# A change to a kernel

A Trainium2 kernel in raw Bass. Each change is traced through the code before it is run; then its result is given, and at the end why.

## The inputs

From the reference program:

~~~python
kernel_name = 'mk_seq_postln_d1_jaxref_r4_92fd38'
_drawn_inputs = setup_inputs
def setup_inputs(seed: int=0):
    np.random.seed(seed)
    _w = jnp.asarray
    def _L0_attn_setup():
        import jax, jax.numpy as jnp
        import numpy as np
        EMBED_DIM = 256
        PROJ_DIM = 64
        key = jax.random.key(seed)
        kx, kq, kk = jax.random.split(key, 3)
        x = jax.random.normal(kx, (8, 1024, EMBED_DIM), dtype=jnp.float32)
        scale = 1.0 / PROJ_DIM ** 0.5
        q_proj = jax.random.normal(kq, (EMBED_DIM, PROJ_DIM), dtype=jnp.float32) * scale
        k_proj = jax.random.normal(kk, (EMBED_DIM, PROJ_DIM), dtype=jnp.float32) * scale
        return {'x': x, 'q_proj': q_proj, 'k_proj': k_proj}
    _L0_attn_in = _L0_attn_setup()
    def _L0_ffn_setup():
        import jax, jax.numpy as jnp
        import numpy as np
        B, S, D, H, E, F, K = (2, 256, 256, 16, 8, 1024, 2)
        EPS = 1e-05
        def _layernorm(x, g, b):
            mu = jnp.mean(x, axis=-1, keepdims=True)
            var = jnp.mean(jnp.square(x - mu), axis=-1, keepdims=True)
            return (x - mu) * jax.lax.rsqrt(var + EPS) * g + b
        key = jax.random.key(seed)
        ks = jax.random.split(key, 12)
        w = lambda k, shape: jax.random.normal(k, shape, dtype=jnp.float32) * 0.02
        return {'x': jax.random.normal(ks[0], (B, S, D), dtype=jnp.float32), 'ln1_g': jnp.ones((D,), jnp.float32), 'ln1_b': jnp.zeros((D,), jnp.float32), 'ln2_g': jnp.ones((D,), jnp.float32), 'ln2_b': jnp.zeros((D,), jnp.float32), 'Wq': w(ks[1], (D, D)), 'Wk': w(ks[2], (D, D)), 'Wv': w(ks[3], (D, D)), 'Wo': w(ks[4], (D, D)), 'Wg': w(ks[5], (D, E)), 'W1': w(ks[6], (E, D, F)), 'b1': jnp.zeros((E, F), jnp.float32), 'W2': w(ks[7], (E, F, D)), 'b2': jnp.zeros((E, D), jnp.float32)}
    _L0_ffn_in = _L0_ffn_setup()
    _d = {'L0_attn_x': _L0_attn_in['x'], 'L0_attn_q_proj': _L0_attn_in['q_proj'], 'L0_attn_k_proj': _L0_attn_in['k_proj'], 'L0_ffn_ln1_g': _L0_ffn_in['ln1_g'], 'L0_ffn_ln1_b': _L0_ffn_in['ln1_b'], 'L0_ffn_ln2_g': _L0_ffn_in['ln2_g'], 'L0_ffn_ln2_b': _L0_ffn_in['ln2_b'], 'L0_ffn_Wq': _L0_ffn_in['Wq'], 'L0_ffn_Wk': _L0_ffn_in['Wk'], 'L0_ffn_Wv': _L0_ffn_in['Wv'], 'L0_ffn_Wo': _L0_ffn_in['Wo'], 'L0_ffn_Wg': _L0_ffn_in['Wg'], 'L0_ffn_W1': _L0_ffn_in['W1'], 'L0_ffn_b1': _L0_ffn_in['b1'], 'L0_ffn_W2': _L0_ffn_in['W2'], 'L0_ffn_b2': _L0_ffn_in['b2']}
    _x0 = _d['L0_attn_x']
    _d['L0_attn_x'] = jax.random.normal(jax.random.fold_in(jax.random.key(seed), 1), (1, 4096, 256), dtype=_x0.dtype)
    del _x0
    return _d
def setup_inputs(seed=0):
    import zlib
    import numpy as np
    out = dict(_drawn_inputs(seed))
    spreads = {'L0_ffn_ln1_g': (1.0, 0.6),
     'L0_ffn_ln1_b': (0.0, 0.8),
     'L0_ffn_ln2_g': (1.0, 0.6),
     'L0_ffn_ln2_b': (0.0, 0.409),
     'L0_ffn_b1': (0.0, 0.618),
     'L0_ffn_b2': (0.0, 0.1)}
    factors = {'L0_ffn_Wq': 8.0, 'L0_ffn_Wk': 8.0}
    for name, (base, spread) in spreads.items():
        noise = np.random.default_rng([zlib.crc32(name.encode()), seed]).standard_normal(out[name].shape)
        drawn = base * np.exp(spread * noise) if base else spread * noise
        out[name] = jnp.asarray(drawn.astype(out[name].dtype))
    for name, factor in factors.items():
        out[name] = (out[name] * factor).astype(out[name].dtype)
    return out
~~~

## The kernel

This version passes the check below. Parts that the changes do not touch are left out, as marked.

~~~python
import concourse.bass as bass
from concourse import mybir
from concourse.alu_op_type import AluOpType as ALU
from contextlib import ExitStack
F32 = mybir.dt.float32
F32R = mybir.dt.float32r
BF16 = mybir.dt.bfloat16
F16 = mybir.dt.float16
U32 = mybir.dt.uint32
I32 = mybir.dt.int32
ACT = mybir.ActivationFunctionType
AX = mybir.AxisListType
ds = bass.ds
P = 128
TOKENS, D = 4096, 256
HALVES = D // P
TILES = TOKENS // P
CHUNK = 512
CHUNKS = TOKENS // CHUNK
TPC = CHUNK // P
PROJ = 64
HEADS, DH = 16, 16
# ... lines 23 to 35 left out
O_COLS = DH + 1
HALF = CHUNK // 2
SIDE = TOKENS // 2
UNITS = SIDE // P
KCH = SIDE // CHUNK
PAIR = 2 * CHUNKS
RING = HEADS * CHUNKS
Q_BUFS = 4
LEAD = 2
SQ = 32
# ... lines 46 to 49 left out
VISITS = ((0, 0, CHUNK),) + tuple((p, lo, lo + HALF) for p in range(1, UNITS // 2) for lo in (0, HALF))
SLOTS = tuple(range(10, 25))
COPY_SLOT, TURN_SLOT = 8, 10
RELU_PAIRS = (1, 3)
FINISH_SLOTS = (0, 2)
RING_BLOCKS = 2 * UNITS + 1
TURN_BLOCK = 2 * TURN_SLOT + 2
# ... lines 57 to 61 left out
    return max(n for n, (pair, lo, hi) in enumerate(VISITS) if pair == t // 2)
class Chain:
    def __init__(self, eng, sem):
        self.eng, self.sem, self.base, self.n = eng, sem, 0, 0
    def enter(self, it, per):
        self.outer, self.per, self.before = self.base, per, self.n
        self.base, self.n = self.base + self.n + it * per, 0
    def leave(self, rounds):
        assert self.n == self.per, (self.n, self.per)
        self.base, self.n = self.outer, self.before + self.per * rounds
# ... lines 72 to 76 left out
def linear_attention(nc, dram, keep):
    with ExitStack() as ctx:
        def sb(name, shape, dt=F32):
            return ctx.enter_context(nc.sbuf_tensor(name, shape, dt))
        def ps(name, shape, dt=F32):
            return ctx.enter_context(nc.psum_tensor(name, shape, dt))
        def sem(name):
            return ctx.enter_context(nc.semaphore(name))
        x_all, v_all, ident = keep["x_all"], keep["v_all"], keep["ident"]
# ... lines 86 to 134 left out
        block = ctx.enter_context(nc.Block())
        def per_chunk(eng, body):
            with eng.Fori(0, CHUNKS // 2 - 1) as it:
                for b in range(2):
                    body(eng.snap(it * 2 + b), b, True)
# ... lines 140 to 142 left out
        def _(sp):
            sp.dma_start(proj_q[:, :, :], dram["q_proj"].rearrange("(j p) e -> p j e", p=P)).then_inc(proj_in, 16)
            sp.dma_start(proj_k[:, :, :], dram["k_proj"].rearrange("(j p) e -> p j e", p=P)).then_inc(proj_in, 16)
            with sp.Fori(0, CHUNKS // 2) as it:
                for b in range(2):
                    c = it * 2 + b
                    sp.wait_ge(x_in_free, c + 1)
                    sp.dma_start(x_in[:, b, :, :], x_chunks[ds(c, 1), :, :, :].rearrange("a p t d -> (a p) t d")
# ... lines 151 to 156 left out
            sp.sem_inc(parts_free, 2)
            with sp.Fori(0, CHUNKS // 2) as it:
                for b in range(2):
                    c = it * 2 + b
                    for s in range(2):
                        sp.wait_ge(low_ready, c * 5 + (s + 6))
                        dst = dram["qs"][:, P * s:P * s + P, ds(c * CHUNK, CHUNK)]
                        sp.dma_start(dst.rearrange("n p t -> p n t"), parts[:, b, s, :, :].bitcast(F32)
                                     ).then_inc(parts_out[b], 16)
                    for s in range(2):
                        sp.wait_ge(low_ready, c * 5 + (s + 8))
                        for n in range(PARTS):
                            dst = dram["ks"][n, P * s:P * s + P, :, ds(c * HALF, HALF)]
# ... lines 170 to 172 left out
                    for j in range(HALVES):
                        dst = dram["kd"][:, P * j:P * j + P, ds(c * HALF, HALF)]
# ... lines 175 to 177 left out
                    sp.sem_inc(parts_free, 1)
# ... lines 179 to 182 left out
        def _(pool):
            nc.gpsimd.memset(ident[:, :], 0.0).then_inc(consts_set, 1)
            nc.gpsimd.memset(kv[:, :], 0.0).then_inc(consts_set, 1)
            pool.wait_ge(consts_set, 2)
            nc.gpsimd.affine_select(out=ident[:, :], in_=ident[:, :], compare_op=ALU.not_equal, fill=1.0,
# ... lines 188 to 192 left out
        def _(pe):
            pe.sem_inc(x_in_free, 2)
            pe.wait_ge(consts_set, 4)
            pe.wait_ge(proj_in, 32)
            def turn_x(c, b):
                pe.wait_ge(x_in_full[b], (c + (2 - b)) * 8)
                for j in range(HALVES):
                    for t in range(TPC):
                        last = nc.tensor.transpose(tr_ps[:, j, P * t:P * t + P], x_in[:, b, t, P * j:P * j + P],
                                                   ident[:, :])
                last.then_inc(xT_in_psum, 1)
            def features(c, b, more):
# ... lines 205 to 213 left out
                if more:
# ... lines 215 to 221 left out
                pe.sem_inc(x_in_free, 1)
            turn_x(0, 0)
            per_chunk(pe, features)
            with pe.Fori(0, CHUNKS // 2) as it:
# ... lines 226 to 235 left out
            def turn(c, b):
                pe.wait_ge(hn_ready, c + 1)
                for j in range(HALVES):
                    for t in range(TPC):
                        last = nc.tensor.transpose(tr_ps[:, j, P * t:P * t + P], hn[:, b, t, P * j:P * j + P], ident[:, :])
                last.then_inc(hnT_in_psum, 1)
            def project(c, b, more):
# ... lines 243 to 250 left out
                for t in range(TPC):
# ... lines 252 to 256 left out
                    if t == 1 and more:
                        turn(c + 1, 1 - b)
            turn(0, 0)
            per_chunk(pe, project)
        @block.scalar
        def _(act):
            act.preload_act_table(ACT.Exp)
            with act.Fori(0, CHUNKS // 2) as it:
                for b in range(2):
# ... lines 266 to 271 left out
                    nc.scalar.activation(q_feat[:, ds(c * CHUNK, CHUNK)], qf_ps, ACT.Exp).then_inc(feat_ready, 1)
            act.wait_ge(feat_ready, 2 * CHUNKS)
            act.sem_inc(num_in_psum, 2)
            with act.Fori(0, CHUNKS // 2) as it:
                for b in range(2):
                    c = it * 2 + b
                    act.wait_ge(num_in_psum, c + 1)
                    nc.scalar.activation(q_here[:, b, :], q_feat[:, ds(c * CHUNK, CHUNK)], ACT.Copy
# ... lines 280 to 286 left out
            act.sem_inc(v_copied, 2)
# ... lines 288 to 292 left out
            def split(c, b, more):
                act.wait_ge(parts_free, c + 1)
                for s in range(4):
                    act.wait_ge(qk_in_psum, c * 4 + (s + 1))
                    nc.scalar.activation(parts[:, b, s, 0, :], qk_ps[:, s, :], ACT.Copy,
                                         scale=(DH ** -0.5 if s < 2 else 1.0)).then_inc(high_ready, 1)
                act.wait_ge(diff_ready, c + 1)
                nc.scalar.activation(parts[:, b, 4, 0, :], k_diff[:, :, :], ACT.Copy).then_inc(high_ready, 1)
                if more:
                    gain_and_bias(c + 1, 1 - b)
                for n in range(2):
                    act.wait_ge(v_in_psum, c * 2 + (n + 1))
                    nc.scalar.activation(v_all[:, ds(c * TPC + 2 * n, 2), :], v_ps[:, 2 * n:2 * n + 2, :],
# ... lines 306 to 309 left out
        def _(dve):
            ch = Chain(dve, dve_chain)
            dve.wait_ge(consts_set, 4)
            with dve.Fori(0, CHUNKS) as c:
                dve.wait_ge(kv_in_psum, c + 1)
                nc.vector.tensor_tensor(kv[:, 0:D], kv[:, 0:D], kv_ps, ALU.add).then_inc(kv_added, 1)
                dve.wait_ge(kv_added, c + 1)
            dve.wait_ge(x_all_full, 16)
            dve.sem_inc(y_ready, 2 * TPC)
            def tile(c, t):
                return x_all[:, ds(c * TPC + t, 1), :].rearrange("p a d -> p (a d)")
            def keep_rows(c):
# ... lines 322 to 325 left out
                ch.inc(nc.vector.tensor_scalar(stats[:, ds(c * TPC * 6, TPC * 6)], stats_here[:, :], 1.0, None, ALU.mult))
                ch.inc(nc.vector.tensor_scalar(x_all[:, ds(c * TPC, TPC), :], y_here[:, :, :], 1.0, None, ALU.mult))
                ch.wait()
            def reciprocal_std(n):
# ... lines 330 to 332 left out
                nc.vector.tensor_scalar(std[:, :], mean_var[:, :, 1], EPS, None, ALU.add).then_inc(var_ready, 1)
# ... lines 334 to 336 left out
            with dve.Fori(0, CHUNKS // 2) as it:
                ch.enter(it, 2 * (2 + 2 * TPC + 2))
                for b in range(2):
                    c = it * 2 + b
                    dve.wait_ge(num_in_psum, c + 3)
                    ch.inc(nc.vector.tensor_scalar(z[:, :], num_ps[:, b, :, D], Z_EPS, None, ALU.add))
# ... lines 343 to 345 left out
                    for t in range(TPC):
                        ch.inc(nc.vector.scalar_tensor_tensor(y_here[:, t, :], num_ps[:, b, t, 0:D], z[:, t:t + 1],
                                                              tile(c, t), ALU.mult, ALU.add))
                    keep_rows(c)
                    dve.sem_inc(y_ready, TPC)
                ch.leave(CHUNKS // 2)
            reciprocal_std(0)
            with dve.Fori(0, CHUNKS) as c:
                ch.enter(c, 2 * TPC + 2)
                for t in range(TPC):
                    ch.inc(nc.vector.tensor_scalar(
                        y_here[:, t, :], tile(c, t), mean_var[:, ds(c * TPC + t, 1), 0], rstd[:, ds(c * TPC + t, 1)],
                        ALU.subtract, ALU.mult))
# ... lines 359 to 361 left out
            dve.sem_inc(x1_ready, 1)
            dve.sem_inc(low_ready, 5)
            def normalize(c, b):
                for t in range(TPC):
                    last = nc.vector.tensor_scalar(
                        hn[:, b, t, :], tile(c, t), mean_var[:, ds(c * TPC + t, 1), 0], rstd[:, ds(c * TPC + t, 1)],
                        ALU.subtract, ALU.mult)
                last.then_inc(hn_ready, 1)
            def split(c, b, more):
                for s in range(4):
                    if s == 2:
                        dve.wait_ge(high_ready, c * 5 + 4)
                        nc.vector.tensor_scalar(k_diff[:, :, :], qk_ps[:, 2:4, HALF:CHUNK], 1.0, None, ALU.mult
# ... lines 375 to 379 left out
                    nc.vector.scalar_tensor_tensor(parts[:, b, s, 1, :], qk_ps[:, s, :], DH ** -0.5 if s < 2 else 1.0,
                                                   parts[:, b, s, 0, :].bitcast(F32), ALU.mult, ALU.subtract
# ... lines 382 to 386 left out
                if more:
                    normalize(c + 1, 1 - b)
            normalize(0, 0)
            per_chunk(dve, split)
def softmax_attention(nc, dram, keep):
    with ExitStack() as ctx:
        def sb(name, shape, dt=F32):
            return ctx.enter_context(nc.sbuf_tensor(name, shape, dt))
        def ps(name, shape, dt=F32):
            return ctx.enter_context(nc.psum_tensor(name, shape, dt))
        def sem(name):
            return ctx.enter_context(nc.semaphore(name))
        v_all, ident = keep["v_all"], keep["ident"]
        q_stage = sb("q_stage", [TOP_ROW + AROWS, Q_BUFS * CHUNK], F32R)
# ... lines 401 to 407 stand in the diff
        excess = sb("excess", [P, CHUNK])
        unit_max = sb("unit_max", [P, 2, TPC, 2 * KCH])
        tile_max = sb("tile_max", [P, TPC])
# ... lines 411 to 422 stand in the diff
        m_done, m_read, excess_ready = sem("m_done"), sem("m_read"), sem("excess_ready")
# ... lines 424 to 432 stand in the diff
            def load_head(h, par):
                for side, at in ((0, 0), (1, TOP_ROW)):
                    for n, part in enumerate(K_PARTS):
                        sp.dma_start(k_ring[at + DH * n:at + DH * n + DH, ds(par, 1), :].bitcast(F32).rearrange("r a k -> r (a k)"),
                                     dram["ks"][part, ds(h * DH, DH), side, :]).then_inc(head_in, 16)
                for n, part in enumerate(K_PARTS):
                    sp.dma_start(kd_ring[DH * n:DH * n + DH, ds(par, 1), :].bitcast(F32).rearrange("r a k -> r (a k)"),
                                 dram["kd"][part, ds(h * DH, DH), :]).then_inc(head_in, 16)
            def load_q(h, qc, buf):
                for at in (0, TOP_ROW):
                    for n, part in enumerate(Q_PARTS):
                        sp.dma_start(q_stage[at + DH * n:at + DH * n + DH, ds(buf * CHUNK, CHUNK)].bitcast(F32),
                                     dram["qs"][part, ds(h * DH, DH), ds(qc * CHUNK, CHUNK)]).then_inc(q_in, 16)
            def rows(n, buf):
                sp.wait_ge(max_ready, n + 1)
                for at in (0, TOP_ROW):
                    for r in range(MROWS):
                        row = q_stage[at + SROWS + r:at + SROWS + r + 1, ds(buf * CHUNK, CHUNK)].bitcast(F32)
# ... lines 451 to 469 stand in the diff
                    n = qc + LEAD + 1
                    load_q(sp.snap(h + n // CHUNKS), n % CHUNKS, n % Q_BUFS)
                if ahead:
# ... lines 473 to 507 stand in the diff
                pool.sem_inc(v_ready, 1)
            def split_max(n):
                pool.wait_ge(max_ready, n)
                pool.wait_ge(tile_max_done, n + 1)
                nc.gpsimd.tensor_tensor(neg_max[:, :], no_max[:, :], tile_max[:, :], ALU.subtract).then_inc(max_split, 1)
                nc.gpsimd.tensor_tensor(max_parts[:, 0, 0:TPC], no_max[:, :], tile_max[:, :], ALU.subtract).then_inc(max_split, 1)
# ... lines 514 to 522 stand in the diff
            pool.wait_ge(tile_max_done, 1)
            nc.gpsimd.tensor_tensor(neg_max[:, :], no_max[:, :], tile_max[:, :], ALU.subtract).then_inc(max_split, 1)
            nc.gpsimd.tensor_tensor(max_parts[:, 0, 0:TPC], no_max[:, :], tile_max[:, :], ALU.subtract).then_inc(max_split, 1)
# ... lines 526 to 532 stand in the diff
                    h = pair * 2 + par
# ... lines 534 to 546 stand in the diff
                    pe.wait_ge(head_in, (it * 2 + (c // CHUNKS + 1)) * HEAD_DMAS)
            def max_pair(it, c, t):
                par, buf = c % PAIR // CHUNKS, c % Q_BUFS
                col = buf * CHUNK + P * (t // KCH)
                key = CHUNK * (t % KCH)
                for k, at in enumerate((0, TOP_ROW)):
                    b = block_of(t, k)
                    past = [r for r in RELU_PAIRS if block_of(r, 0) in (b - 3, b - 3 + RING_BLOCKS)]
                    if past and c * RING_BLOCKS + b > 2:
                        done = sum(r < t for r in RELU_PAIRS)
                        pe.wait_ge(excess_ready, it * (PAIR * len(RELU_PAIRS)) + (c * len(RELU_PAIRS) + done))
                    elif c * RING_BLOCKS + b > 2:
                        pe.wait_ge(m_read, it * (PAIR * RING_BLOCKS) + (c * RING_BLOCKS + b - 2))
                    ring = kd_ring if k == 0 and t in RELU_PAIRS else k_ring
                    nc.tensor.matmul(m_ps[:, b % 3, :], q_stage[at:at + SROWS, col:col + P],
                                     ring[at:at + SROWS, par, key:key + CHUNK], start=True, stop=True).then_inc(m_done, 1)
            def scores(it, c, t):
                par, buf = c % PAIR // CHUNKS, c % Q_BUFS
                if c * UNITS + t > 1:
                    pe.wait_ge(exp_done, it * (PAIR * UNITS) + (c * UNITS + t - 1))
                for k, at in enumerate((0, TOP_ROW)):
                    last = nc.tensor.matmul(s_ps[:, t % 2, k, :], k_ring[at:at + AROWS, par, P * t:P * t + P],
                                            q_stage[at:at + AROWS, buf * CHUNK:buf * CHUNK + CHUNK], start=True, stop=True)
                last.then_inc(s_done, 1)
            def values(it, c, visit):
                par, i = c % PAIR // CHUNKS, it * PAIR + c
                if visit == 0 and c > 0:
                    pe.wait_ge(o_copied, i)
                if visit == 0 and c % CHUNKS == 0:
                    pe.wait_ge(v_ready, it * 2 + (c // CHUNKS + 1))
                pair, lo, hi = VISITS[visit]
                for t in (2 * pair, 2 * pair + 1):
                    for k in range(2):
                        at = SQ * (2 * (t % 2) + k)
                        last = nc.tensor.matmul(o_ps[at:at + SQ, lo:hi], v_here[:, par, first_tile(t) + 2 * k, :],
# ... lines 582 to 594 stand in the diff
                pe.wait_ge(rows_in, (it * PAIR + (c + 1)) * ROW_DMAS)
                for t in range(UNITS):
                    scores(it, c, t)
                    if ahead:
                        max_pair(it, c + LEAD, t)
                    for visit, slot in enumerate(SLOTS):
                        if slot == t:
# ... lines 602 to 609 stand in the diff
                    max_pair(0, n, t)
            chunk(0, 0, True)
            for it in range(HEADS // 2 - 1):
                for c in range(1, PAIR + 1):
                    chunk(it, c, True)
            for c in range(1, PAIR):
                chunk(HEADS // 2 - 1, c, c + LEAD < PAIR)
            pe.wait_ge(exp_done, RING * UNITS)
# ... lines 618 to 624 stand in the diff
            def excess_pair(n, t):
                act.wait_ge(m_done, n * (2 * UNITS) + (2 * t + 1))
# ... lines 627 to 632 stand in the diff
                    if ahead and t in RELU_PAIRS:
                        excess_pair(i + LEAD, t)
                    act.wait_ge(s_done, i * UNITS + (t + 1))
                    if not first:
                        act.wait_ge(pv_done, i * len(VISITS) + (visit_of(t) + 1 - len(VISITS)))
                    nc.scalar.activation(probs[:, t, :, :], s_ps[:, t % 2, :, :], ACT.Exp).then_inc(exp_done, 1)
                    if t == COPY_SLOT and not first:
                        copy_o(i)
            for n in range(LEAD):
                for t in RELU_PAIRS:
                    excess_pair(n, t)
            chunk(0, True, first=True)
            with act.Fori(1, RING - LEAD) as i:
                chunk(i, True)
            for i in range(RING - LEAD, RING):
                chunk(i, False)
            copy_o(RING)
        @block.vector
        def _(dve):
            nc.vector.memset(unit_max[:, :, :, :], LEAST).then_inc(unit_set, 1)
            nc.vector.memset(no_max[:, :], 0.0).then_inc(unit_set, 1)
            nc.vector.memset(max_parts[:, :, :].bitcast(F32), 0.0).then_inc(unit_set, 1)
            dve.wait_ge(unit_set, 3)
            def pair(n, t, b, skip):
                qt, j = t // KCH, t % KCH
                if t in RELU_PAIRS:
                    dve.wait_ge(excess_ready, n * len(RELU_PAIRS) + (RELU_PAIRS.index(t) + 1))
                    dve.wait_ge(m_done, n * (2 * UNITS) + (2 * t + 2))
                    dve.sem_inc(dve_passed, 1)
                    nc.vector.tensor_tensor_reduce(excess[:, :], m_ps[:, block_of(t, 1) % 3, :], excess[:, :], 1.0, LEAST,
                                                   ALU.add, ALU.max, unit_max[:, b, qt, 2 * j:2 * j + 1]
                                                   ).then_inc(m_read, 2 + skip)
                    return
                for k in range(2):
# ... lines 667 to 678 stand in the diff
                    nc.vector.tensor_reduce(tile_max[:, :], unit_max[:, b, :, :], AX.X, ALU.max).then_inc(tile_max_done, 1)
                if step == 1:
# ... lines 681 to 714 stand in the diff
    ch.wait()
    nc.vector.tensor_scalar(std[:, :], mean_var[:, :, 1], EPS, None, ALU.add).then_inc(var_ready, 1)
    dve.wait_ge(std_ready, n + 1)
    ch.inc(nc.vector.reciprocal(rstd[:, :], std[:, :]))
    ch.wait()
def output_projection(nc, dram, keep):
    with ExitStack() as ctx:
        def sb(name, shape, dt=F32):
            return ctx.enter_context(nc.sbuf_tensor(name, shape, dt))
        def sem(name):
            return ctx.enter_context(nc.semaphore(name))
        x1, x2, ident = keep["x_all"], keep["v_all"], keep["ident"]
# ... lines 727 to 732 left out
        of_head = sb("of_head", [P, CHUNKS, HEADS, DH])
        banks = ctx.enter_context(nc.psum_tensor("banks_o", [P, 8, CHUNK], F32))
# ... lines 735 to 741 left out
        block = ctx.enter_context(nc.Block())
        @block.sync
        def _(sp):
            sp.dma_start(z_in[:, :], dram["z"]).then_inc(z_full, 16)
            sp.dma_start(w_o[:, :, :], dram["Wo"].rearrange("(j p) e -> p j e", p=P)).then_inc(wo_in, 16)
            for c in range(CHUNKS):
                if c >= 2:
                    sp.wait_ge(chunk_in[c % 2], c // 2 * 48)
                for j in range(HALVES):
                    src = dram["ctx"][c, HEADS // 2 * j:HEADS // 2 * j + HEADS // 2, :, :]
# ... lines 752 to 754 left out
        def _(act):
            act.preload_act_table(ACT.Copy)
            for c in range(CHUNKS):
                nc.scalar.activation(of_head[:, c, :, :],
                                     ident[:, c:HEADS * CHUNKS:CHUNKS].unsqueeze(2).to_broadcast([P, HEADS, DH]), ACT.Copy
                                     ).then_inc(picks_made, 1)
        @block.tensor
        def _(pe):
            def spread(c):
# ... lines 764 to 768 left out
                for j in range(HALVES):
                    heads = of_head[:, c, HEADS // 2 * j:HEADS // 2 * j + HEADS // 2, :].rearrange("p h d -> p (h d)")
# ... lines 771 to 786 left out
        def _(pool):
            for c in range(CHUNKS):
                pool.wait_ge(x2_ready, c + 1)
                own = slice(TPC * c, TPC * c + TPC)
                nc.gpsimd.tensor_tensor(x1[:, own, :], x1[:, own, :], x2[:, own, :], ALU.add).then_inc(x1_added, 1)
        @block.vector
        def _(dve):
            dve.wait_ge(z_full, 16)
            nc.vector.reciprocal(z_inv[:, :], z_in[:, :]).then_inc(z_ready, 1)
            def scale(c):
# ... lines 797 to 800 left out
                for j in range(HALVES):
                    nc.vector.tensor_tensor(headsT[:, c % 2, j, :], ctxT[:, c, j, :], z_ps[:, c % 2, j, :], ALU.mult
                                            ).then_inc(headsT_ready, 1)
            scale(0)
            for c in range(CHUNKS):
# ... lines 806 to 808 left out
                nc.vector.tensor_tensor(x2[:, TPC * c:TPC * c + TPC, :], att_ps[:, c % 2, :, :],
                                        x1[:, TPC * c:TPC * c + TPC, :], ALU.add).then_inc(x2_ready, 1)
# ... lines 811 to 813 left out
def routing(nc, dram, keep):
    with ExitStack() as ctx:
        def sb(name, shape, dt=F32):
            return ctx.enter_context(nc.sbuf_tensor(name, shape, dt))
        def sem(name):
            return ctx.enter_context(nc.semaphore(name))
        x2, ident, stats = keep["v_all"], keep["ident"], keep["stats"]
# ... lines 821 to 833 left out
        pair = sb("pair", [P, TILES])
        zeros = sb("zero_rows", [P, TPC, D])
        banks = ctx.enter_context(nc.psum_tensor("banks_r", [P, 6, CHUNK], F32))
# ... lines 837 to 845 left out
        block = ctx.enter_context(nc.Block())
        @block.sync
        def _(sp):
            sp.dma_start(w_g[:, :, :], dram["Wg"].rearrange("(j p) e -> p j e", p=P)).then_inc(router_in, 16)
            sp.wait_ge(zeros_set, 1)
            with sp.Fori(0, SLOT_TILES + 1) as j:
                sp.dma_start(dram["slots"][ds(j * CHUNK, CHUNK), :].rearrange("(t p) d -> p t d", p=P), zeros[:, :, :]
# ... lines 853 to 889 left out
        def _(pe):
            pe.wait_ge(router_in, 16)
            def turn(c):
# ... lines 893 to 895 left out
                for j in range(HALVES):
                    for t in range(TPC):
                        last = nc.tensor.transpose(tr_ps[:, c % 2, j, P * t:P * t + P],
                                                   hn[:, c % 2, t, P * j:P * j + P], ident[:, :])
                last.then_inc(turned, 1)
            turn(0)
            for c in range(CHUNKS):
                if c + 1 < CHUNKS:
                    turn(c + 1)
# ... lines 905 to 914 left out
        def _(dve):
# ... lines 916 to 920 left out
            for c in range(CHUNKS):
# ... lines 922 to 924 left out
                for t in range(TPC):
                    at = TPC * c + t
                    last = nc.vector.tensor_scalar(hn[:, c % 2, t, :], x2[:, at, :], mean_var[:, at, 0:1], rstd[:, at:at + 1],
                                                   ALU.subtract, ALU.mult)
# ... lines 929 to 935 left out
            do(nc.vector.tensor_reduce(total[:, :], prob[:, :, :], AX.X, ALU.add))
            do(nc.vector.reciprocal(total[:, :], total[:, :]))
            do(nc.vector.tensor_tensor(prob[:, :, :], prob[:, :, :], total[:, :].unsqueeze(2).to_broadcast(wide),
                                       ALU.mult))
# ... lines 940 to 944 left out
            do(nc.vector.tensor_tensor(pair[:, :], top[:, :, 0], top[:, :, 1], ALU.add))
            do(nc.vector.reciprocal(pair[:, :], pair[:, :]))
            ch.inc(nc.vector.tensor_scalar(chosen_at[:, :, :], top_at[:, :, 0:TOP], 1.0, None, ALU.mult))
            do(nc.vector.tensor_tensor(chosen_share[:, :, :], top[:, :, 0:TOP],
                                       pair[:, :].unsqueeze(2).to_broadcast([P, TILES, TOP]), ALU.mult))
def dispatch(nc, dram, keep):
    with ExitStack() as ctx:
        def sb(name, shape, dt=F32):
            return ctx.enter_context(nc.sbuf_tensor(name, shape, dt))
        def sem(name):
            return ctx.enter_context(nc.semaphore(name))
# ... lines 956 to 976 left out
        counts_ps = ctx.enter_context(nc.psum_tensor("counts_ps", [P, 2, CHUNK], F32))
# ... lines 978 to 983 left out
        block = ctx.enter_context(nc.Block())
        @block.sync
        def _(sp):
            sp.wait_ge(slots_ready, 1)
            e = sp.value_load(tile_expert[0:1, 0:1], min_val=0, max_val=EXPERTS - 1)
            sp.dma_start(w1_in[:, :, :], dram["W1"][ds(e, 1), :, :].rearrange("a (j p) f -> p (a j) f", p=P)
                         ).then_inc(w_in, 16)
            sp.dma_start(w2_in[:, :, :], dram["W2"][ds(e, 1), :, :].rearrange("a (p t) d -> (a p) t d", t=FT)
# ... lines 992 to 1016 left out
        def _(dve):
# ... lines 1018 to 1027 left out
            nc.vector.tensor_tensor(both[:, :, :], picks[:, 0, :, :], picks[:, 1, :, :], ALU.add).then_inc(both_ready, 1)
            dve.wait_ge(counted, 2)
            ch.inc(nc.vector.tensor_scalar(totals[:, :, :], total_ps, 1.0, None, ALU.mult))
            do(nc.vector.tensor_scalar(sums[:, 0, :, :], total_ps, 1.0, None, ALU.mult))
            now, far = 0, 1
            while far < TILES:
                ch.inc(nc.vector.tensor_scalar(sums[:, 1 - now, 0:far, :], sums[:, now, 0:far, :], 1.0, None, ALU.mult))
                do(nc.vector.tensor_tensor(sums[:, 1 - now, far:TILES, :], sums[:, now, far:TILES, :],
                                           sums[:, now, 0:TILES - far, :], ALU.add))
                now, far = 1 - now, far * 2
            do(nc.vector.tensor_tensor(rank[:, :, :], sums[:, now, :, :], totals[:, :, :], ALU.subtract))
            do(nc.vector.tensor_tensor(rank[:, :, :], rank[:, :, :], within_ps, ALU.add))
            do(nc.vector.tensor_scalar(starts[:, :], count[:, 0:EXPERTS], float(CHUNK), None, ALU.mult))
# ... lines 1041 to 1043 left out
            do(nc.vector.tensor_reduce(tiles_of[:, :], table[:, :, :], AX.X, ALU.add))
            do(nc.vector.tensor_tensor(table[:, :, :], experts_row.to_broadcast(square),
                                       count[:, 0:EXPERTS].unsqueeze(2).to_broadcast(square), ALU.is_le))
            do(nc.vector.tensor_tensor(table[:, :, :], table[:, :, :], tiles_of[:, :].unsqueeze(1).to_broadcast(square),
                                       ALU.mult))
            do(nc.vector.tensor_reduce(tile_end[:, :], table[:, :, :], AX.X, ALU.add))
            do(nc.vector.tensor_tensor(base[:, :], tile_end[:, :], tiles_of[:, :], ALU.subtract))
            do(nc.vector.tensor_scalar(base[:, :], base[:, :], float(CHUNK), None, ALU.mult))
# ... lines 1052 to 1061 left out
            dve.sem_inc(slots_ready, 1)
# ... lines 1063 to 1072 left out
def experts(nc, dram, keep):
    with ExitStack() as ctx:
        def sb(name, shape, dt=F32):
            return ctx.enter_context(nc.sbuf_tensor(name, shape, dt))
        def sem(name):
            return ctx.enter_context(nc.semaphore(name))
        ident, tile_expert = keep["ident"], keep["tile_expert"]
# ... lines 1080 to 1119 left out
        def _(sp):
            def load_rows(j, b):
                sp.wait_ge(rows_used, j + 1)
                sp.sem_inc(sync_passed, 1)
                sp.dma_start(rows[:, b, :, :], dram["slots"][ds(j * CHUNK, CHUNK), :].rearrange("(t p) d -> p t d", p=P)
                             ).then_inc(rows_full[b], 16)
            def load_bias(j, b):
                sp.wait_ge(y_read, j * 2 + 2)
                sp.sem_inc(sync_passed, 1)
# ... lines 1129 to 1131 left out
                sp.dma_start(b2_here[:, b, :], dram["b2"][ds(e, 1), :].to_broadcast([P, D])).then_inc(bias_full[b], 16)
            def load(j, b, first):
# ... lines 1134 to 1138 left out
                sp.sem_inc(sync_passed, 1)
# ... lines 1140 to 1143 left out
                sp.sem_inc(sync_passed, 1)
# ... lines 1145 to 1152 left out
        def _(pool):
# ... lines 1154 to 1159 left out
            def split(j, b, first):
                if first:
                    pool.sem_inc(w_ready, W_OPS)
                    pool.sem_inc(w1_split, 1)
                    pool.sem_inc(w2_split, 1)
# ... lines 1165 to 1177 left out
                pool.sem_inc(w1_split, 1)
                pool.wait_ge(hidden_used, j * FT + (4 - FT))
                pool.wait_ge(w2_full, j * 16)
                nc.gpsimd.tensor_tensor(w2_high[:, b, :, :], w2_in[:, :, :],
                                        zero[:, :].unsqueeze(2).to_broadcast([P, FT, D]), ALU.add).then_inc(w_ready, 1)
# ... lines 1183 to 1186 left out
                pool.sem_inc(w2_split, 1)
            per_tile(split)(pool)
        @block.tensor
        def _(pe):
            pe.sem_inc(ups_done, 2)
            pe.sem_inc(hidden_used, 4)
            pe.sem_inc(rows_used, 2)
            def turn(j, b):
# ... lines 1195 to 1218 left out
            def tile(j, b, first):
                pe.wait_ge(w_ready, j * W_OPS + 6)
                pe.wait_ge(m_ready, j + 1)
                pe.sem_inc(rows_used, 1)
# ... lines 1223 to 1231 left out
                pe.sem_inc(ups_done, 1)
# ... lines 1233 to 1237 left out
        def _(act):
            act.preload_act_table(ACT.Gelu_apprx_tanh)
            act.sem_inc(low_done, 2)
            act.sem_inc(y_read, 4)
# ... lines 1242 to 1249 left out
            def store(j):
                act.wait_ge(y_read, j * 2 + 6)
                act.dma_start(dram["y_slots"][ds(j * CHUNK, CHUNK), :].rearrange("(t p) d -> p t d", p=P), y_out[:, :, :]
                              ).then_inc(stored, 16)
            def tile(j, b, first):
                act.wait_ge(bias_full[b], nth(j, b) * 2)
                for f in range(FT):
# ... lines 1257 to 1267 left out
                    if f == FT - 1 and not first:
                        act.wait_ge(stored, j * 16)
                        act.sem_inc(y_free, 1)
# ... lines 1271 to 1275 left out
        def _(dve):
# ... lines 1277 to 1296 left out
            dve.sem_inc(y_free, 1)
# ... lines 1298 to 1300 left out
def combine(nc, dram, keep):
    with ExitStack() as ctx:
        def sb(name, shape, dt=F32):
            return ctx.enter_context(nc.sbuf_tensor(name, shape, dt))
        def sem(name):
            return ctx.enter_context(nc.semaphore(name))
# ... lines 1307 to 1337 left out
        def _(dve):
            ch = Chain(dve, dve_chain)
            def finish(c):
# ... lines 1341 to 1351 left out
            for c in range(CHUNKS):
# ... lines 1353 to 1371 left out
                nc.vector.tensor_scalar(std[:, b, :], mean_var[:, :, 1], EPS, None, ALU.add).then_inc(var_ready, 1)
# ... lines 1373 to 1380 left out
def program(nc, dram):
    def left(stack, name, shape, dt=F32):
        return stack.enter_context(nc.sbuf_tensor(name, shape, dt))
    def right(stack, name, shape, dt=F32):
        return stack.enter_context(nc.sbuf_tensor(name, shape, dt, side="right"))
# ... lines 1386 to 1417 left out
def kernel(**inputs):
# ... lines 1419 to 1422 left out
    arrays, dram = {}, {}
# ... lines 1424 to 1426 left out
        dram[name] = nc.dram_tensor("in_" + name, a.shape, F32, kind="ExternalInput").ap()
# ... lines 1428 to 1430 left out
    dram["ctx"] = nc.dram_tensor("ctx_dram", (CHUNKS, HEADS, DH, CHUNK), F32).ap()
    dram["z"] = nc.dram_tensor("z_dram", (HEADS * CHUNKS, CHUNK), F32).ap()
    dram["x1"] = nc.dram_tensor("x1_dram", (P, TILES, D), F32).ap()
# ... lines 1434 to 1439 left out
~~~

## The check

Each version is built for the chip and then run in the instruction-level simulator with its race detector on. The run must end, and the outputs must be finite and agree with the reference within bounds. A version can fail by a data race, a semaphore race, a deadlock, NaN or inf, wrong values, a read of memory that it has not written, or a refusal by the build. The simulator fills memory that was never written with NaN and refuses most reads of bytes that still belong to an earlier tile. The race detector takes semaphore waits and drains, with what follows from them, as order. Queue order serves between TensorE's matmuls and transposes, except in the row-tile case below; on another engine it does not order a compute instruction's write after an earlier compute instruction's read, whatever the distance. It also counts as data races, when nothing orders them, two engines on one PSUM bank and 32-partition quadrant, reads included; two matmuls from different row tiles of one tiling mode into one bank and quadrant; and two Pool instructions in which different Q7 cores both read or both write the same 16 partitions, the cores being counted from each operand's start partition. A wait on an engine's compute instruction covers its earlier compute instructions. Most reads of SBUF or PSUM bytes last written under another tensor's name are refused, padding included.

## Change 1, to the kernel above

~~~diff
--- before.py
+++ after.py
@@ -401,7 +401,6 @@
         k_ring = sb("k_ring", [TOP_ROW + AROWS, 2, SIDE], F32R)
         kd_ring = sb("kd_ring", [SROWS, 2, SIDE], F32R)
         v_here = sb("v_here", [P, 2, TILES, SQ])
-        gather = sb("gather", [P, SQ])
         probs = sb("probs", [P, UNITS, 2, CHUNK])
         no_max = sb("no_max", [P, TPC])
         neg_max = sb("neg_max", [P, TPC])
@@ -411,12 +410,12 @@
         max_parts = sb("max_parts", [P, MROWS, SQ], F32R)
         max_turned = sb("max_turned", [P, MROWS, SQ])
         o_here = sb("o_here", [P, CHUNK])
-        ctx_stage = sb("ctx_stage", [P, 2, P])
+        o_groups = sb("o_groups", [O_COLS, P // SQ - 1, CHUNK])
+        ctx_stage = sb("ctx_stage", [O_COLS, CHUNK])
         s_ps = ps("s_ps", [P, 2, 2, CHUNK])
         m_ps = ps("m_ps", [P, 3, CHUNK])
         o_ps = ps("o_ps", [P, CHUNK])
-        ones_set, v_consts, gather_chain, gather_ready = (
-            sem("ones_set"), sem("v_consts"), sem("gather_chain"), sem("gather_ready"))
+        ones_set, v_consts = sem("ones_set"), sem("v_consts")
         head_in, q_in = sem("head_in"), sem("q_in")
         v_ready, v_chain = sem("v_ready"), sem("v_chain")
         s_done, exp_done, pv_done = sem("s_done"), sem("exp_done"), sem("pv_done")
@@ -424,9 +423,9 @@
         unit_set, tile_max_done, max_split, max_ready = (
             sem("unit_set"), sem("tile_max_done"), sem("max_split"), sem("max_ready"))
         rows_in = sem("rows_in")
-        o_copied, o_turned = sem("o_copied"), sem("o_turned")
+        o_copied, o_aligned, o_added, o_summed = sem("o_copied"), sem("o_aligned"), sem("o_added"), sem("o_summed")
         dve_passed, pool_passed = sem("dve_passed"), sem("pool_passed")
-        ctx_out = [sem("ctx_out0"), sem("ctx_out1")]
+        ctx_out = sem("ctx_out")
         block = ctx.enter_context(nc.Block())
         @block.sync
         def _(sp):
@@ -451,19 +450,22 @@
                         row = row.rearrange("a (t b n) -> a t b n", t=TPC, b=P // SQ)
                         for b in range(P // SQ):
                             sp.dma_start(row[:, :, b, :], max_turned[SQ * b:SQ * b + TPC, r, :]).then_inc(rows_in, 16)
-            def store(n, b, h, qc):
-                sp.wait_ge(m_read, n * RING_BLOCKS + ((LEAD + 1) * RING_BLOCKS + TURN_BLOCK + 1))
-                for t in range(TPC):
-                    sp.dma_start(dram["ctx"][ds(qc, 1), ds(h, 1), :, P * t:P * t + P].rearrange("a b c x -> (a b c) x"),
-                                 ctx_stage[SQ * t:SQ * t + DH, b, :]).then_inc(ctx_out[b], 16)
-                sp.dma_start(dram["z"][ds(h * CHUNKS + qc, 1), :].rearrange("a (t x) -> (a t) x", t=TPC),
-                             ctx_stage[DH:P:SQ, b, :]).then_inc(ctx_out[b], 16)
+            def align(n):
+                sp.wait_ge(o_copied, n + 1)
+                for g in range(1, P // SQ):
+                    sp.dma_start(o_groups[:, g - 1, :], o_here[SQ * g:SQ * g + O_COLS, :]).then_inc(o_aligned, 16)
+            def store(n, h, qc):
+                sp.wait_ge(o_summed, n + 2)
+                sp.dma_start(dram["ctx"][ds(qc, 1), ds(h, 1), :, :].rearrange("a b c x -> (a b c) x"),
+                             ctx_stage[0:DH, :]).then_inc(ctx_out, 16)
+                sp.dma_start(dram["z"][ds(h * CHUNKS + qc, 1), :], ctx_stage[DH:O_COLS, :]).then_inc(ctx_out, 16)
+            sp.sem_inc(ctx_out, 2 * 16)
             sp.wait_ge(ones_set, 1)
             load_head(sp.snap(0), sp.snap(0))
             for i in range(LEAD + 1):
                 load_q(sp.snap(0), i, i)
             rows(0, 0)
-            def chunk(h, qc, loads=True, more=True, ahead=True, before=True):
+            def chunk(h, qc, loads=True, more=True, ahead=True, before=2):
                 i = sp.snap(h * CHUNKS + qc)
                 if loads:
                     sp.wait_ge(s_done, i * UNITS + 1)
@@ -473,35 +475,30 @@
                     rows(i + 1, (qc + 1) % Q_BUFS)
                 if more and qc == 0:
                     load_head(sp.snap(h + 1), sp.snap((h + 1) & 1))
-                if before:
-                    store(i - 1, 1 - qc % 2, sp.snap(h - 1) if qc == 0 else h, (qc - 1) % CHUNKS)
+                if before >= 2:
+                    store(i - 2, sp.snap(h - 1) if qc < 2 else h, (qc - 2) % CHUNKS)
+                if before >= 1:
+                    align(i - 1)
             for qc in range(CHUNKS):
-                chunk(sp.snap(0), qc, before=qc > 0)
+                chunk(sp.snap(0), qc, before=qc)
             with sp.Fori(1, HEADS - 1) as h:
                 for qc in range(CHUNKS):
                     chunk(h, qc)
             for qc in range(CHUNKS):
                 chunk(sp.snap(HEADS - 1), qc, loads=qc + LEAD + 1 < CHUNKS, more=False, ahead=qc + 1 < CHUNKS)
-            store(RING - 1, 1, sp.snap(HEADS - 1), CHUNKS - 1)
-            for b in range(2):
-                sp.wait_ge(ctx_out[b], 16 * (TPC + 1) * (RING // 2))
+            store(RING - 2, sp.snap(HEADS - 1), CHUNKS - 2)
+            align(RING - 1)
+            store(RING - 1, sp.snap(HEADS - 1), CHUNKS - 1)
+            sp.wait_ge(ctx_out, 2 * 16 * (RING + 1))
         @block.gpsimd
         def _(pool):
             ch = Chain(pool, v_chain)
             nc.gpsimd.memset(k_ring[:, :, :].bitcast(F32), 1.0).then_inc(ones_set, 1)
             nc.gpsimd.memset(v_here[:, :, :, :], 0.0).then_inc(v_consts, 1)
-            nc.gpsimd.memset(gather[:, :], 0.0).then_inc(v_consts, 1)
+            pool.wait_ge(v_consts, 1)
+            nc.gpsimd.memset(v_here[:, :, :, DH:O_COLS], 1.0).then_inc(v_consts, 1)
             pool.wait_ge(v_consts, 2)
-            nc.gpsimd.memset(v_here[:, :, :, DH:O_COLS], 1.0).then_inc(v_consts, 1)
-            nc.gpsimd.tensor_tensor(gather[:, 0:O_COLS], ident[:, 0:O_COLS], ident[:, SQ:SQ + O_COLS], ALU.add
-                                    ).then_inc(gather_chain, 1)
-            for n in range(2, P // SQ):
-                pool.wait_ge(gather_chain, n - 1)
-                nc.gpsimd.tensor_tensor(gather[:, 0:O_COLS], gather[:, 0:O_COLS], ident[:, SQ * n:SQ * n + O_COLS], ALU.add
-                                        ).then_inc(gather_chain, 1)
-            pool.wait_ge(gather_chain, P // SQ - 1)
-            pool.wait_ge(v_consts, 3)
-            pool.sem_inc(gather_ready, 1)
+            pool.sem_inc(o_summed, 1)
             def copy_v(h, par):
                 ch.inc(nc.gpsimd.tensor_copy(v_here[:, par, :, 0:DH], v_all[:, :, ds(h * DH, DH)]))
                 ch.wait()
@@ -514,9 +511,18 @@
                 pool.wait_ge(max_split, n * 3 + 2)
                 nc.gpsimd.tensor_tensor(max_parts[:, 1, 0:TPC], neg_max[:, :], max_parts[:, 0, 0:TPC].bitcast(F32), ALU.subtract
                                         ).then_inc(max_split, 1)
-            def split_maxima(lo, hi):
+            def sum_o(n):
+                pool.wait_ge(o_aligned, n * (16 * (P // SQ - 1)) + 16 * (P // SQ - 1))
+                pool.wait_ge(ctx_out, n * (2 * 16) + 2 * 16)
+                nc.gpsimd.tensor_tensor(ctx_stage[:, :], o_here[0:O_COLS, :], o_groups[:, 0, :], ALU.add).then_inc(o_added, 1)
+                pool.wait_ge(o_added, n * 2 + 1)
+                nc.gpsimd.tensor_tensor(ctx_stage[:, :], ctx_stage[:, :], o_groups[:, 1, :], ALU.add).then_inc(o_added, 1)
+                pool.wait_ge(o_added, n * 2 + 2)
+                nc.gpsimd.tensor_tensor(ctx_stage[:, :], ctx_stage[:, :], o_groups[:, 2, :], ALU.add).then_inc(o_summed, 1)
+            def split_and_sum(lo, hi):
                 with pool.Fori(lo, hi) as i:
-                    split_max(i + 1)
+                    split_max(i + 2)
+                    sum_o(i)
             for h in range(2):
                 copy_v(h, h)
             pool.wait_ge(unit_set, 3)
@@ -526,7 +532,9 @@
             pool.wait_ge(max_split, 2)
             nc.gpsimd.tensor_tensor(max_parts[:, 1, 0:TPC], neg_max[:, :], max_parts[:, 0, 0:TPC].bitcast(F32), ALU.subtract
                                     ).then_inc(max_split, 1)
-            split_maxima(0, CHUNKS + 1)
+            split_max(pool.snap(1))
+            split_and_sum(0, CHUNKS - 1)
+            split_max(pool.snap(CHUNKS + 1))
             with pool.Fori(0, HEADS // 2 - 1) as pair:
                 ch.enter(pair, 2)
                 for par in range(2):
@@ -534,13 +542,19 @@
                     pool.wait_ge(pv_done, (h + 1) * (CHUNKS * len(VISITS)))
                     pool.sem_inc(pool_passed, 1)
                     copy_v(h + 2, par)
-                    with pool.Fori(1, CHUNKS + 1) as qc:
-                        split_max(pool.snap((h + 1) * CHUNKS + qc + 1))
+                    sum_o(pool.snap((h + 1) * CHUNKS - 1))
+                    with pool.Fori(0, CHUNKS - 1) as qc:
+                        i = pool.snap((h + 1) * CHUNKS + qc)
+                        split_max(i + 2)
+                        sum_o(i)
+                    split_max(pool.snap((h + 2) * CHUNKS + 1))
                 ch.leave(HEADS // 2 - 1)
-            split_maxima((HEADS - 1) * CHUNKS + 1, RING - 1)
+            sum_o(pool.snap((HEADS - 1) * CHUNKS - 1))
+            split_and_sum((HEADS - 1) * CHUNKS, RING - 2)
+            for n in (RING - 2, RING - 1):
+                sum_o(pool.snap(n))
         @block.tensor
         def _(pe):
-            pe.wait_ge(gather_ready, 1)
             def load_waits(it, c):
                 pe.wait_ge(q_in, (it * PAIR + max(c + 1, LEAD + 1)) * Q_DMAS)
                 if c % CHUNKS == 0:
@@ -582,13 +596,6 @@
                                                 probs[:, t, k, lo:hi], start=(pair == 0), stop=(pair == UNITS // 2 - 1),
                                                 skip_group_check=True)
                 last.then_inc(pv_done, 1)
-            def turn_o(it, c):
-                pe.wait_ge(o_copied, it * PAIR + c)
-                pe.wait_ge(m_read, it * (PAIR * RING_BLOCKS) + ((c + LEAD) * RING_BLOCKS + TURN_BLOCK - 2))
-                for t in range(TPC):
-                    last = nc.tensor.matmul(m_ps[SQ * t:SQ * t + SQ, TURN_BLOCK % 3, 0:P], gather[:, :],
-                                            o_here[:, P * t:P * t + P], start=True, stop=True)
-                last.then_inc(o_turned, 1)
             def chunk(it, c, ahead):
                 if ahead:
                     load_waits(it, c + LEAD)
@@ -602,8 +609,6 @@
                             values(it, c, visit)
                         if slot == t + UNITS and c > 0:
                             values(it, c - 1, visit)
-                    if t == TURN_SLOT and c > 0:
-                        turn_o(it, c)
             for n in range(LEAD):
                 load_waits(0, n)
                 for t in range(UNITS):
@@ -618,7 +623,6 @@
             for visit, slot in enumerate(SLOTS):
                 if slot >= UNITS:
                     values(HEADS // 2 - 1, PAIR - 1, visit)
-            turn_o(HEADS // 2 - 1, PAIR)
         @block.scalar
         def _(act):
             act.preload_act_table(ACT.Exp)
@@ -627,6 +631,7 @@
                 nc.scalar.activation(excess[:, :], m_ps[:, block_of(t, 0) % 3, :], ACT.Relu).then_inc(excess_ready, 1)
             def copy_o(i):
                 act.wait_ge(pv_done, i * len(VISITS))
+                act.wait_ge(o_summed, i)
                 nc.scalar.activation(o_here[:, :], o_ps[:, :], ACT.Copy).then_inc(o_copied, 1)
             def chunk(i, ahead, first=False):
                 for t in range(UNITS):
@@ -667,12 +672,6 @@
                     dve.wait_ge(m_done, n * (2 * UNITS) + (2 * t + k + 1))
                     nc.vector.tensor_reduce(unit_max[:, b, qt, 2 * j + k:2 * j + k + 1], m_ps[:, block_of(t, k) % 3, :],
                                             AX.X, ALU.max).then_inc(m_read, 1 + skip * k)
-            def copy_ctx(i, b, stores):
-                dve.wait_ge(o_turned, i)
-                if stores is not None:
-                    dve.wait_ge(ctx_out[b], stores * (16 * (TPC + 1)))
-                nc.vector.tensor_scalar(ctx_stage[:, b, :], m_ps[:, TURN_BLOCK % 3, 0:P], 1.0, None, ALU.mult
-                                        ).then_inc(m_read, 1)
             def finish_max(n, b, step):
                 if step == 0:
                     dve.wait_ge(m_read, n * RING_BLOCKS + RING_BLOCKS)
@@ -681,34 +680,20 @@
                     dve.wait_ge(max_split, n * 3 + 3)
                     nc.vector.transpose(max_turned[:, :, :].rearrange("p r n -> p (r n)"),
                                         max_parts[:, :, :].bitcast(F32).rearrange("p r n -> p (r n)")).then_inc(max_ready, 1)
-            def chunk(n, b, ahead=True, finish=True, turn=True, stores=None):
+            def chunk(n, b, ahead=True, finish=True):
                 for t in range(UNITS):
                     if ahead:
-                        pair(n, t, b, 1 if t == TURN_SLOT and not turn else 0)
-                    if t == TURN_SLOT and turn:
-                        if not ahead:
-                            dve.wait_ge(m_read, n * RING_BLOCKS)
-                            dve.sem_inc(m_read, TURN_BLOCK)
-                        copy_ctx(n - LEAD, 1 - b, stores)
-                        if not ahead:
-                            dve.wait_ge(m_read, n * RING_BLOCKS + TURN_BLOCK + 1)
-                            dve.sem_inc(m_read, RING_BLOCKS - 1 - TURN_BLOCK)
+                        pair(n, t, b, 1 if t == TURN_SLOT else 0)
                     if finish and not ahead and t == FINISH_SLOTS[0]:
                         dve.wait_ge(rows_in, (RING - 1) * ROW_DMAS)
                     if finish and t in FINISH_SLOTS:
                         finish_max(n - 1, 1 - b, FINISH_SLOTS.index(t))
-            chunk(0, 0, finish=False, turn=False)
-            chunk(1, 1, turn=False)
-            chunk(2, 0, turn=False)
-            chunk(3, 1)
-            chunk(4, 0)
-            chunk(5, 1, stores=1)
-            with dve.Fori(3, RING // 2) as it:
+            chunk(0, 0, finish=False)
+            chunk(1, 1)
+            with dve.Fori(1, RING // 2) as it:
                 for b in range(2):
-                    chunk(dve.snap(it * 2 + b), b, stores=it + (b - 2))
-            chunk(RING, 0, ahead=False, stores=RING // 2 - 2)
-            chunk(RING + 1, 1, ahead=False, finish=False, stores=RING // 2 - 1)
-            chunk(RING + 2, 0, ahead=False, finish=False, stores=RING // 2 - 1)
+                    chunk(dve.snap(it * 2 + b), b)
+            chunk(RING, 0, ahead=False)
 def row_statistics(nc, dve, ch, stats, mean_var, std, rstd, var_ready, std_ready, n):
     for t in range(TILES):
         ch.inc(nc.vector.bn_aggr(mean_var[:, t, :], stats[:, 6 * t:6 * t + 6]))
~~~

### Trace

1. Hunks in order.
   - Buffers: `gather` goes, `o_groups` [17,3,512] arrives, and `ctx_stage` becomes [17,512].
   - Semaphores: the gather ones and `o_turned` go; `o_aligned`, `o_added` and `o_summed` arrive; `ctx_out` becomes one.
   - SP: `store` is rewritten and `align` is new; each chunk now stores i-2 and aligns i-1.
   - Pool: gather set-up goes, `sum_o` arrives, and the loops are re-cut.
   - PE: the `gather_ready` wait and `turn_o` go.
   - ACT: `copy_o` also waits on `o_summed`.
   - DVE: `copy_ctx` goes; slot 10 always skips block 22; chunks end at RING.

2. Space. 128 B of gather and 1024 B of old `ctx_stage` leave; 6144 + 2048 B come, so growth is 7040 B per partition. The large printed tensors are probs 65536, both key rings 32768, v_all 32768, q_stage 8192, v_here 8192, excess and o_here 4096. With new ones they come to about 160 KB; even a resident 32 KiB x_all stays well below 208 KiB. PSUM is unchanged: 4+3+1 banks.

3. Does every block of m_ps keep its count without `copy_ctx`? UNITS = 16, RING_BLOCKS = 33, TURN_BLOCK = 22. `pair(n, t, b, 1 if t == TURN_SLOT else 0)` makes slot 10, k = 1 add `1 + skip * k` = 2, so the chunk totals 33. PE at b = 23 waits for 21, meaning blocks 0..20 are read; b-3 is 20. At b = 24 it waits for 22, which is met only by block 21's read, taking the count from 21 to 23. At b = 25 the bank was last used by block 19, as 22 is now empty. Next chunk's b = 0 waits for 33c-2, covering block 30. Slot 10 is not in RELU_PAIRS. `block_of` is in left-out lines, but the skip argument was already used for chunks without a turn. The counts hold, and only DVE raises this semaphore.

4. DVE trips: chunk 0, chunk 1, then it = 1..63 gives 2..127, then RING without pairs. `finish_max(127, ...)` waits 128*33 on `m_read`, which has been reached. Does removing the `o_turned` wait open a race on max_turned? At chunk n slot 2 DVE has passed `m_done` of chunk n's first pairs, which PE issues in its chunk n-2 after `rows_in` for n-1 chunks, that is rows 0..n-2. The transpose for n-1 therefore follows those DMAs; the last trip has its explicit `rows_in` wait. unit_max and tile_max are ordered through `max_split`.

5. Pool's sequence by hand. Split 0, split 1; i = 0..6 gives split 2..8 and sum 0..6; then split 9. For h = 0: the `pv_done` wait for 8 chunks, copy_v(2), sum 7, split 10..16 with sum 8..14, split 17. For h = 13: sum 111, split 114..120 with sum 112..118, split 121. Then sum 119, split 122..127 with sum 120..125, then 126 and 127. Each index occurs once, in order; the Chain still counts 2 per pair.

6. Which accesses of o_here meet? `copy_o(i)` stores chunk i-1's result and makes `o_copied` i. `align(n)` waits n+1, so it reads chunk n. `sum_o(n)` waits 48(n+1) on `o_aligned`, all three DMAs. `copy_o(i)` waits `o_summed >= i`; with the initial 1 that is sum i-2 finished, and that sum had waited for the align reads of the same data. For i = 1 the initial increment suffices; for i = 2 sum 0 is required; for i = 128 sum 126. No overwrite meets a reader.

7. Is o_groups overwritten early? `align(n)` follows `o_copied` n+1, whose copy followed sum n-1. The third add carries the increment and follows the other two by `o_added` 2n+1 and 2n+2. This also proves all previous align increments arrived, so two batches never mix on `o_aligned`, the hazard the Trainium skill's DMA page describes for DMAs sharing a semaphore.

8. ctx_stage. The first add of sum n waits 32n+32 on `ctx_out`: the 32 primed plus stores 0..n-1. `store(n)` waits n+2, meaning sum n is done. Sum 0 needs only the priming; the last wait is 32*129 = 32+128*32. Can a later store fill an earlier wait? Store n is issued only after sum n has passed its wait, so no. The DMA page of the Trainium skill advises a DMA semaphore be zero at first use, whereas `sp.sem_inc(ctx_out, 2 * 16)` primes it. Nothing printed shows the arithmetic or a DMA depending on that start value; increments are additive and the full count is always waited for. This stays a small doubt.

9. Pool accesses. All three adds start at partition 0 on 17 partitions, so cores match on every operand; each dependent add waits on `o_added`. All operands are SBUF fp32 of [17,512]; none is PSUM.

10. Deadlock? Take SP chunk i: q load, rows(i+1), store(i-2), align(i-1). Sum i needs align i in SP chunk i+1, behind rows(i+2), which needs split i+2; Pool issues that just before sum i. Store i-2 needs sum i-2, whose align went out in SP chunk i-1. Sum n's `ctx_out` wait needs store n-1, placed in SP chunk n+1 ahead of align n. ACT's `copy_o(i)` at slot 8 of chunk i needs sum i-2, whose split i depends on max blocks PE issues by its chunk i-1. No cycle appears.

11. Head boundary: split 9 precedes Pool's `pv_done` wait for head 0, which finishes in PE chunk 8 at t = 8. PE chunk 8 needs rows 8 and v_ready for head 1, copied beforehand. `copy_o(8)` needs sum 6, issued before the Pool wait. Sum 7 then needs align 7 (SP chunk 8), and split 10 is needed by rows 10 in SP chunk 9. At the end, store 126, align 127 (after `o_copied` 128), sum 127 and store 127 follow in turn. It drains.

12. The removed `gather_ready` also ordered PE behind v_here's ones. Now Pool waits `v_consts` 2 before copy_v, and PE waits `v_ready` before values. The k_ring ones reach PE through `ones_set`, SP's loads and `head_in`. The two memsets of v_here are separated by `v_consts` 1.

13. Values and addresses. Groups at 0, 32, 64, 96 each hold rows 0..16 written by a matmul of 32 columns, so the DMA reads [17,512] of written data. Their sum equals the gather product. ctx takes rows 0..15 as [16,512], z row 16 as [1,512]. For qc < 2 the head is h-1 and qc-2 wraps to 6 or 7; in the first head `before=qc` suppresses these.

14. Weighing: no fault found. The riskiest new access is ACT's overwrite of o_here, closed by `act.wait_ge(o_summed, i)`; next is the primed DMA semaphore. The forecast is that the version passes.

Verdict before the run: it passes the check (chance of passing: 85 in 100).

### Result

The version passed the check. It also gave the right result on a Trainium2 chip.

## Why change 1 passed

A near version deadlocked:

~~~text
DeadlockException: Deadlock detected!
simulate(): machine quiescent with 41 timeline(s) still parked — deadlock:
  core 0 I-1737: parked on SemWait { wait: SyncWait { sync_type: semaphore, id: 150, ant_name: Some("max_ready"), wait_mode: sem_ge_reg, wait_value: None, wait_reg: Some("SP_tmp_1734") }, receive_overhead_ns: 0 }
  core 0 I-25247: parked on SemWait { wait: SyncWait { sync_type: semaphore, id: 141, ant_name: Some("s_done"), wait_mode: sem_ge_reg, wait_value: None, wait_reg: Some("Activation_tmp_25243") }, receive_overhead_ns: 4 }
[cut]
~~~

From that version to this one:

~~~diff
--- before.py
+++ after.py
@@ -533,6 +533,7 @@
             nc.gpsimd.tensor_tensor(max_parts[:, 1, 0:TPC], neg_max[:, :], max_parts[:, 0, 0:TPC].bitcast(F32), ALU.subtract
                                     ).then_inc(max_split, 1)
-            split_max(1)
+            split_max(pool.snap(1))
             split_and_sum(0, CHUNKS - 1)
+            split_max(pool.snap(CHUNKS + 1))
             with pool.Fori(0, HEADS // 2 - 1) as pair:
                 ch.enter(pair, 2)
@@ -542,10 +543,13 @@
                     pool.sem_inc(pool_passed, 1)
                     copy_v(h + 2, par)
-                    with pool.Fori(0, CHUNKS) as qc:
+                    sum_o(pool.snap((h + 1) * CHUNKS - 1))
+                    with pool.Fori(0, CHUNKS - 1) as qc:
                         i = pool.snap((h + 1) * CHUNKS + qc)
-                        split_max(i + 1)
-                        sum_o(i - 1)
+                        split_max(i + 2)
+                        sum_o(i)
+                    split_max(pool.snap((h + 2) * CHUNKS + 1))
                 ch.leave(HEADS // 2 - 1)
-            split_and_sum((HEADS - 1) * CHUNKS - 1, RING - 2)
+            sum_o(pool.snap((HEADS - 1) * CHUNKS - 1))
+            split_and_sum((HEADS - 1) * CHUNKS, RING - 2)
             for n in (RING - 2, RING - 1):
                 sum_o(pool.snap(n))
~~~

The place most easily broken is a head boundary on the Pool queue. `pool.wait_ge(pv_done, (h + 1) * (CHUNKS * len(VISITS)))` blocks until PE has run the last visit of head 0. That visit's slot is 24, so it runs at t = 8 of PE chunk 8. Meanwhile PE chunk 8 issues the maxima of chunk 10 into three banks, pacing on `m_read`. DVE, after pair 2 of chunk 10, waits in `finish_max(9, ...)` for `max_split` 30, which only split 9 supplies.

In the near version the splits before the Pool wait end at 8; split 9 is `split_max(i + 1)` at i = 8, behind that wait. DVE then stops reading, PE stalls before t = 8, and `pv_done` never arrives. This matches the message: SP parked on `max_ready` (likely `rows(9)`, which needs 10) and ACT on `s_done` (likely for the scores PE cannot reach).

Here `split_max(pool.snap(CHUNKS + 1))` issues split 9 first, and `split_max(pool.snap((h + 2) * CHUNKS + 1))` does the same for each later head. `sum_o` of a head's last chunk stays behind the wait, since its data needs that same last visit. The rule comes from the code: an in-order queue and these waits; the two parked waits printed in the message fit the near version's cycle, while the lines for Pool, PE and DVE are cut.

The trace in hindsight. The forecast was right. Step 11 decided it, with "split 9 precedes Pool's `pv_done` wait"; step 5 had listed that order correctly. Step 11 gave an incomplete reason: it named rows 8 and `v_ready` for PE chunk 8, but not DVE's wait for `max_split` 30, which makes split 9 necessary before t = 8. Step 10's "No cycle appears" omitted the same edge. Recounted: 3 × 9 + 3 = 30, splits 1 to 9 before the first wait, sums 0 to 127 once each, `ctx_out` 32 × 129, growth 7040 B all hold. Step 3 relies on `block_of`, which is left out. The result settles step 8's doubt about the primed `ctx_out`: the check and the chip run both came out right.

To carry over. When work is re-cut on an in-order queue around a wait for a whole head, list which later steps other engines need in order to reach that wait's value, through every bounded ring they share, and check that each is queued before the wait.
